# Inverse square roots of the group norm and the two layer norms: an activation-table reciprocal root plus one Newton step

A Trainium2 kernel in raw Bass, reviewed for correctness before it was run.

## The reference

~~~python
import numpy as np
import jax
import jax.numpy as jnp
def _softmax(x, axis=-1):
    return jax.nn.softmax(x, axis=axis)
def _gelu(x):
    return jax.nn.gelu(x, approximate=True)
def _silu(x):
    return jax.nn.silu(x)
def _sigmoid(x):
    return jax.nn.sigmoid(x)
def _layernorm(x, axis=-1, eps=1e-05):
    m = jnp.mean(x, axis=axis, keepdims=True)
    v = jnp.var(x, axis=axis, keepdims=True)
    return (x - m) / jnp.sqrt(v + eps)
def _scatter_add(tgt, idx, src, axis=0):
    return tgt.at[idx].add(src)
def _segment_sum(src, seg, n):
    return jax.ops.segment_sum(src, seg, n)
kernel_name = 'mk_conv_attn_hybrid_d2_conv_nchw128_r2_6cfd5d'
def setup_inputs(seed: int=0):
    np.random.seed(seed)
    _w = jnp.asarray
    def _rec_inputs():
        import jax
        import jax.numpy as jnp
        _gk = jax.random.key(seed)
        x = -0.000929 + 1 * jax.random.normal(jax.random.fold_in(_gk, 1), (2, 64, 32, 32), jnp.float32)
        return x
    x = _rec_inputs()
    def _L0_conv_setup():
        import jax, jax.numpy as jnp
        import numpy as np
        B, C, H, W = (2, 64, 32, 32)
        NUM_HEADS = 8
        GN_GROUPS = 8
        GN_EPS = 1e-05
        key = jax.random.key(seed)
        ks = jax.random.split(key, 11)
        s = 0.02
        return {'x': jax.random.normal(ks[0], (B, C, H, W), dtype=jnp.float32), 'Wq': jax.random.normal(ks[1], (C, C), dtype=jnp.float32) * s, 'bq': jnp.zeros((C,), dtype=jnp.float32), 'Wk': jax.random.normal(ks[2], (C, C), dtype=jnp.float32) * s, 'bk': jnp.zeros((C,), dtype=jnp.float32), 'Wv': jax.random.normal(ks[3], (C, C), dtype=jnp.float32) * s, 'bv': jnp.zeros((C,), dtype=jnp.float32), 'Wo': jax.random.normal(ks[4], (C, C), dtype=jnp.float32) * s, 'bo': jnp.zeros((C,), dtype=jnp.float32), 'gn_w': jnp.ones((C,), dtype=jnp.float32), 'gn_b': jnp.zeros((C,), dtype=jnp.float32)}
    _L0_conv_all = _L0_conv_setup()
    _L0_conv_in = {k: v for k, v in _L0_conv_all.items() if k in ('Wq', 'bq', 'Wk', 'bk', 'Wv', 'bv', 'Wo', 'bo', 'gn_w', 'gn_b')}
    del _L0_conv_all
    def _L1_attn_setup():
        import jax, jax.numpy as jnp
        import numpy as np
        B, N, D = (8, 1024, 64)
        N_LAYER, N_HEAD = (4, 8)
        PARAMS_STD = 0.05
        def _attention(V, Q, Z):
            n = Z.shape[1]
            Attn = jnp.einsum('bni,ij,bmj->bnm', Z, Q, Z)
            values = jnp.einsum('ij,bnj->bni', V, Z)
            return jnp.einsum('bnm,bmi->bni', Attn, values) / n
        key = jax.random.key(seed)
        kz, kv, kq = jax.random.split(key, 3)
        Z = jax.random.normal(kz, (B, N, D), dtype=jnp.float32)
        v_matrix = PARAMS_STD * jax.random.normal(kv, (N_LAYER, N_HEAD, 1, D, D), dtype=jnp.float32)
        q_matrix = PARAMS_STD * jax.random.normal(kq, (N_LAYER, N_HEAD, 1, D, D), dtype=jnp.float32)
        return {'Z': Z, 'v_matrix': v_matrix, 'q_matrix': q_matrix}
    _L1_attn_all = _L1_attn_setup()
    _L1_attn_in = {k: v for k, v in _L1_attn_all.items() if k in ('v_matrix', 'q_matrix')}
    del _L1_attn_all
    def _L1_ffn_setup():
        import jax, jax.numpy as jnp
        import numpy as np
        B, N, D, C, E, K = (8, 4096, 64, 64, 8, 2)
        key = jax.random.key(seed)
        k0, k1, k2 = jax.random.split(key, 3)
        x = jax.random.normal(k0, (B, N, D), dtype=jnp.float32)
        router_w = jax.random.normal(k1, (D, E), dtype=jnp.float32) * 0.05
        router_b = jnp.zeros((E,), dtype=jnp.float32)
        expert_w = jax.random.normal(k2, (E, D, C), dtype=jnp.float32) * (1.0 / np.sqrt(D))
        expert_b = jnp.zeros((E, C), dtype=jnp.float32)
        return {'x': x, 'router_w': router_w, 'router_b': router_b, 'expert_w': expert_w, 'expert_b': expert_b}
    _L1_ffn_all = _L1_ffn_setup()
    _L1_ffn_in = {k: v for k, v in _L1_ffn_all.items() if k in ('router_w', 'router_b', 'expert_w', 'expert_b')}
    del _L1_ffn_all
    return {'x': x, 'L0_conv_Wq': _L0_conv_in['Wq'], 'L0_conv_bq': _L0_conv_in['bq'], 'L0_conv_Wk': _L0_conv_in['Wk'], 'L0_conv_bk': _L0_conv_in['bk'], 'L0_conv_Wv': _L0_conv_in['Wv'], 'L0_conv_bv': _L0_conv_in['bv'], 'L0_conv_Wo': _L0_conv_in['Wo'], 'L0_conv_bo': _L0_conv_in['bo'], 'L0_conv_gn_w': _L0_conv_in['gn_w'], 'L0_conv_gn_b': _L0_conv_in['gn_b'], 'L1_attn_v_matrix': _L1_attn_in['v_matrix'], 'L1_attn_q_matrix': _L1_attn_in['q_matrix'], 'L1_ffn_router_w': _L1_ffn_in['router_w'], 'L1_ffn_router_b': _L1_ffn_in['router_b'], 'L1_ffn_expert_w': _L1_ffn_in['expert_w'], 'L1_ffn_expert_b': _L1_ffn_in['expert_b']}
def reference(x, L0_conv_Wq, L0_conv_bq, L0_conv_Wk, L0_conv_bk, L0_conv_Wv, L0_conv_bv, L0_conv_Wo, L0_conv_bo, L0_conv_gn_w, L0_conv_gn_b, L1_attn_v_matrix, L1_attn_q_matrix, L1_ffn_router_w, L1_ffn_router_b, L1_ffn_expert_w, L1_ffn_expert_b):
    import jax
    import jax.numpy as jnp
    def _L0_conv_ref(x, Wq, bq, Wk, bk, Wv, bv, Wo, bo, gn_w, gn_b):
        import jax, jax.numpy as jnp
        import numpy as np
        B, C, H, W = (2, 64, 32, 32)
        NUM_HEADS = 8
        GN_GROUPS = 8
        GN_EPS = 1e-05
        b, c, h, w = x.shape
        nh = NUM_HEADS
        dh = c // nh
        scale = dh ** (-0.5)
        x_seq = x.reshape(b, c, h * w).transpose(0, 2, 1)
        def proj(W, bias):
            y = jnp.einsum('bnc,dc->bnd', x_seq, W) + bias
            return y.reshape(b, -1, nh, dh).transpose(0, 2, 1, 3)
        q = proj(Wq, bq)
        k = proj(Wk, bk)
        v = proj(Wv, bv)
        attn = jnp.einsum('bhnd,bhmd->bhnm', q, k) * scale
        attn = jax.nn.softmax(attn, axis=-1)
        out = jnp.einsum('bhnm,bhmd->bhnd', attn, v)
        out = out.transpose(0, 2, 1, 3).reshape(b, -1, c)
        out = jnp.einsum('bnc,dc->bnd', out, Wo) + bo
        out = out.transpose(0, 2, 1).reshape(b, c, h, w)
        g = GN_GROUPS
        og = out.reshape(b, g, c // g, h, w)
        mean = jnp.mean(og, axis=(2, 3, 4), keepdims=True)
        var = jnp.var(og, axis=(2, 3, 4), keepdims=True)
        og = (og - mean) * jax.lax.rsqrt(var + GN_EPS)
        normed = og.reshape(b, c, h, w) * gn_w[None, :, None, None] + gn_b[None, :, None, None]
        return normed + x
    def _L1_attn_ref(Z, v_matrix, q_matrix):
        import jax, jax.numpy as jnp
        import numpy as np
        B, N, D = (8, 1024, 64)
        N_LAYER, N_HEAD = (4, 8)
        PARAMS_STD = 0.05
        def _attention(V, Q, Z):
            n = Z.shape[1]
            Attn = jnp.einsum('bni,ij,bmj->bnm', Z, Q, Z)
            values = jnp.einsum('ij,bnj->bni', V, Z)
            return jnp.einsum('bnm,bmi->bni', Attn, values) / n
        n_layer, n_head = (v_matrix.shape[0], v_matrix.shape[1])
        for i in range(n_layer):
            Zi = Z
            residues = jnp.zeros_like(Zi)
            for j in range(n_head):
                Vij = v_matrix[i, j, 0]
                Qij = q_matrix[i, j, 0]
                residues = residues + _attention(Vij, Qij, Zi)
            Z = Zi + residues / n_head
        return Z
    def _L1_ffn_ref(x, router_w, router_b, expert_w, expert_b):
        import jax, jax.numpy as jnp
        import numpy as np
        B, N, D, C, E, K = (8, 4096, 64, 64, 8, 2)
        router_probs = jax.nn.softmax(x @ router_w + router_b, axis=-1)
        top_p, top_i = jax.lax.top_k(router_probs, K)
        top_p = top_p / jnp.sum(top_p, axis=-1, keepdims=True)
        expert_out = jnp.einsum('bnd,edc->bnec', x, expert_w) + expert_b
        gathered = jnp.take_along_axis(expert_out, top_i[..., None], axis=2)
        return jnp.einsum('bnk,bnkc->bnc', top_p, gathered)
    def _gn(v, G=32, eps=1e-05):
        B_, C_, H_, W_ = v.shape
        g = v.reshape(B_, G, C_ // G, H_, W_)
        m = jnp.mean(g, axis=(2, 3, 4), keepdims=True)
        s = jnp.var(g, axis=(2, 3, 4), keepdims=True)
        return ((g - m) / jnp.sqrt(s + eps)).reshape(v.shape)
    def _ln_c(v, eps=1e-06):
        m = jnp.mean(v, axis=1, keepdims=True)
        s = jnp.var(v, axis=1, keepdims=True)
        return (v - m) / jnp.sqrt(s + eps)
    def _ln_t(v, eps=1e-05):
        m = jnp.mean(v, axis=-1, keepdims=True)
        s = jnp.var(v, axis=-1, keepdims=True)
        return (v - m) / jnp.sqrt(s + eps)
    def _to_tokens(v):
        B_, C_, H_, W_ = v.shape
        return v.reshape(B_, C_, H_ * W_).transpose(0, 2, 1)
    def _from_tokens(t, like):
        B_, C_, H_, W_ = like.shape
        return t.transpose(0, 2, 1).reshape(B_, C_, H_, W_)
    x = _L0_conv_ref(x, L0_conv_Wq, L0_conv_bq, L0_conv_Wk, L0_conv_bk, L0_conv_Wv, L0_conv_bv, L0_conv_Wo, L0_conv_bo, L0_conv_gn_w, L0_conv_gn_b)
    t = _to_tokens(x)
    t = t + _L1_attn_ref(_ln_t(t), L1_attn_v_matrix, L1_attn_q_matrix)
    t = t + _L1_ffn_ref(_ln_t(t), L1_ffn_router_w, L1_ffn_router_b, L1_ffn_expert_w, L1_ffn_expert_b)
    x = _from_tokens(t, x)
    return x
_drawn_inputs = setup_inputs
def setup_inputs(seed=0):
    import zlib
    import numpy as np
    out = dict(_drawn_inputs(seed))
    spreads = {'L0_conv_bq': (0.0, 0.8),
     'L0_conv_bk': (0.0, 0.8),
     'L0_conv_bv': (0.0, 0.1),
     'L0_conv_bo': (0.0, 0.1),
     'L0_conv_gn_w': (1.0, 0.2),
     'L0_conv_gn_b': (0.0, 0.1),
     'L1_ffn_router_b': (0.0, 0.1),
     'L1_ffn_expert_b': (0.0, 0.317)}
    factors = {'L0_conv_Wq': 6.742, 'L0_conv_Wk': 8.0, 'L0_conv_Wv': 4.363}
    for name, (base, spread) in spreads.items():
        noise = np.random.default_rng([zlib.crc32(name.encode()), seed]).standard_normal(out[name].shape)
        drawn = base * np.exp(spread * noise) if base else spread * noise
        out[name] = jnp.asarray(drawn.astype(out[name].dtype))
    for name, factor in factors.items():
        out[name] = (out[name] * factor).astype(out[name].dtype)
    return out
~~~

## The kernel before

This version passed the check below.

Parts that the change does not touch are left out, as marked.

~~~python
from contextlib import ExitStack
from concourse import mybir
ALU = mybir.AluOpType
ACT = mybir.ActivationFunctionType
AX_X = mybir.AxisListType.X
AX_XY = mybir.AxisListType.XY
AX_XYZ = mybir.AxisListType.XYZ
F32 = mybir.dt.float32
F32R = mybir.dt.float32r
BF16 = mybir.dt.bfloat16
U32 = mybir.dt.uint32
P = 128
B = 2
C = 64
N = 1024
H = 8
DH = C // H
NH = 512
HALVES = N // NH
TT = N // P
QB = 256
QT = QB // P
PP = H // 2
BLOCKS = [(b, pp, qh) for b in range(B) for pp in range(PP) for qh in range(HALVES)]
UNITS = TT * len(BLOCKS)
HT = NH // P
VW = 32
LAYERS = 4
NHEAD = 8
E = 8
SCALE = float(DH) ** -0.5
EPS = 1e-5
PARTS = 3
HG = 4
MAX_ROW = 96
SPLIT = 2
OPERAND_LOADS = 10
COMBOS = SPLIT * SPLIT
HEAD_AT = 64
TOP_ROW = COMBOS * DH
HALF_ROWS = 64
SCORE_ROWS = TOP_ROW + SPLIT
CHUNKS = (("q", 0), ("k", 0), ("k", 1), ("q", 1))
BY_POOL_CHUNK = 3
WARM_COLS = 256
SMALL_BANK = 3
FIRST_IDLE = 30
TOGETHER = 2
RUNS = UNITS // TOGETHER
RUNS_OF = TT // TOGETHER
PAIRS_OF = 2 * TOGETHER
PHASE = 3
VALUES_LAG = 4
MAX_BANKS = 4
ROWS_AHEAD = 3
LEAD = TT + 2
CATCH_UP = (0, 1)
V_TILES = {2: (0, 1), 5: (1, 3), 6: (3, 5), 7: (5, 7), 8: (7, 8)}
FILL = 8
DIRECT = 2
NORM_LAG = 3
NORM_GROUPS = ((0, 5), (5, 10), (10, 13))
TOKEN_RING = 10
NORM_AFTER = 5
LAST = len(BLOCKS) - 1
LATE = LAST - 2
ATTN_T_BANKS = (6, 0, 4)
ST_BANKS = (4, 5, 6)
WIDE_BANKS = (0, 4, 2)
WIDE_SMALL = 6
PV_BANK = 7
P_RING = 8
IN_REST = 10
IN_GATES = 12
PROJ_BANKS = (1, 3, 2)
CEN_BANKS = (0, 2, 4, 5)
QUARTER = N // P // 4
LN1_ORDER = (2, 3, 0, 1)
PIECES = ((0, 4), (4, 6), (6, 8))
YT_BANKS = (6, 7, 0, 1)
GT_BANKS = (2, 5)
GB_BANKS = (3, 4, 0, 1, 5, 2)
MOE_BANKS = (6, 7)
OUT_PIECES = ((0, NH), (NH, NH + QB), (NH + QB, N))
MOE = [(c, b, k) for c in range(2) for k in range(E // 2) for b in range(B)]
BY_POOL = [i for i in range(B, len(MOE) - B) if i % 3 == 2]
BY_DVE = [i for i in range(len(MOE)) if i not in BY_POOL]
SCALED = 6
def conv_attn_hybrid_kernel(nc, x, wqk, sel, wv, wo, cols, bv_row, vt, q_pairs, router, expw, expb, rb_row, consts, cbf, ones, out):
    with ExitStack() as ctx:
        def sb(name, shape, dt=F32):
            return ctx.enter_context(nc.sbuf_tensor(name, shape, dt))
        def sem(name):
            return ctx.enter_context(nc.semaphore(name))
        parts_dram = nc.dram_tensor("parts_scratch", (B, SPLIT, P, N), F32, kind="Internal").ap()
        psum = ctx.enter_context(nc.psum_tensor("psum", [P, 8, 512], F32))
# ... lines 97 to 194 left out
        S = {n: sem(n) for n in names}
# ... lines 196 to 219 left out
        FIRST_WIDE = min(g for g in range(RUNS) if not max_jobs(g))
        WIDE_PAIR = PAIRS_OF * FIRST_WIDE
# ... lines 222 to 241 left out
        ST_JOBS = [("max_r", 0, 0)]
# ... lines 243 to 272 left out
        def _(sp):
            sp.dma_start(x_sb[:, 0:NH], x[:, 0:NH]).then_inc(S["in_x0"], 16)
            sp.dma_start(consts_sb[:, 0, :], consts[:, 0:P]).then_inc(S["in_eye"], 16)
            sp.dma_start(cols_sb[:], cols).then_inc(S["in_cols"], 16)
            sp.dma_start(x_sb[:, NH:], x[:, NH:]).then_inc(S["in_x1"], 16)
            sp.dma_start(wv_sb[:], wv).then_inc(S["in_v"], 16)
# ... lines 279 to 355 left out
        def _(pe):
# ... lines 357 to 639 left out
            pe.wait_ge(S["off_sq_ready"], 1)
            column(5, avg, off_sq[:], False, True).then_inc(S["var_full"], 1)
            pe.wait_ge(S["neg_mean_ready"], 1)
            for i in (1, 2, 0):
# ... lines 644 to 669 left out
            for l in range(LAYERS):
# ... lines 671 to 688 left out
                if l < LAYERS - 1:
                    by_image(6, gram, w_l).then_inc(S["u_full"], 1)
                    by_image(7, w_l, tt_l if l else eye2_sb).then_inc(S["tt_full"], 1)
                    pe.wait_ge(S["u_ready"], l + 1)
                    by_image(5, w_l, u_l).then_inc(S["gram_full"], 1)
# ... lines 694 to 705 left out
            for i in range(4):
                pe.wait_ge(S["t2_ready"], i // 2 + 1 if i < 3 else 3)
                for t in range(QUARTER * i, QUARTER * (i + 1)):
                    last = nc.tensor.matmul(cen2[:, t, 0:P + B * E], t2[:, t * P:(t + 1) * P], cen_rw[:],
# ... lines 710 to 779 left out
        def _(pool):
# ... lines 781 to 804 left out
            pool.wait_ge(S["rep_act"], len(CHUNKS) + 1)
            nc.gpsimd.tensor_tensor(qop[:, 0, NH:], rep_q1[:], rep_part[:, BY_POOL_CHUNK, :], ALU.add).then_inc(S["rep_pool"], 1)
            chain = [3]
            def link(ins):
                chain[0] += 1
                ins.then_inc(S["pool_chain"], 1)
                pool.wait_ge(S["pool_chain"], chain[0])
            split_done = {}
            def split(first, parts, rest_, last_inc):
# ... lines 814 to 819 left out
            def normalize(blk):
# ... lines 821 to 823 left out
                nc.gpsimd.tensor_tensor(dst.rearrange("p t (h d) -> p t h d", h=2),
                                        o_tok[:, blk % TOKEN_RING, :, 0:DH].rearrange("p (t h) d -> p t h d", h=2),
                                        rden[:, blk % TOKEN_RING, :, :].rearrange("p t (h o) -> p t h o", o=1)
                                        .broadcast_to([P, HT, 2, DH]), ALU.mult).then_inc(S["normed"], 1)
            for blk in range(len(BLOCKS)):
                for first, end in divided_at(blk):
# ... lines 830 to 833 left out
                if blk < DIRECT or blk == LAST:
# ... lines 835 to 838 left out
                    top = wide[:, :, :, TOP_ROW:TOP_ROW + 1]
                    link(nc.gpsimd.tensor_copy(top, value))
                    nc.gpsimd.tensor_tensor(wide[:, :, :, TOP_ROW + 1:TOP_ROW + 2], value, top.bitcast(F32),
                                            ALU.subtract).then_inc(S["max_split"], 1)
                else:
                    if blk >= DIRECT + 2:
                        pool.wait_ge(S["st_full"], st_index["max_t", blk - 2, 0] + 1)
                    value = negmax[:, i, :].rearrange("p (h t) -> p h t", h=2)
                    top, low = (max_part[:, i, :, k, :] for k in range(SPLIT))
                    link(nc.gpsimd.tensor_copy(top.bitcast(F32R), value))
                    nc.gpsimd.tensor_tensor(low.bitcast(F32R), value, top, ALU.subtract).then_inc(S["max_split"], 1)
                pool.wait_ge(S["max_split"], blk + 1)
                if blk == 0:
# ... lines 852 to 854 left out
                    nc.gpsimd.tensor_tensor(v_at, v_at,
                                            bv_sb[:].rearrange("p (o h d) -> p o h d", o=1, d=DH).broadcast_to([P, TT, B * H, DH]),
                                            ALU.add).then_inc(S["v_ready"], 1)
                    pool.wait_ge(S["v_ready"], 1)
                if blk == DIRECT:
# ... lines 860 to 862 left out
                    pool.wait_ge(S["gate_zeroed"], 1)
                for hf in range(HALVES if blk == 1 else 0):
                    at = slice(hf * NH, (hf + 1) * NH)
                    pool.wait_ge(S["st_done"], st_index["qk", hf, 0] + 1)
                    link(nc.gpsimd.tensor_copy(part[0][:, 1, at].bitcast(F32R), rest[:, 1, at]))
                    nc.gpsimd.tensor_tensor(part[1][:, 1, at].bitcast(F32R), rest[:, 1, at], part[0][:, 1, at],
                                            ALU.subtract).then_inc(S["parts1"], 1)
# ... lines 870 to 872 left out
                if blk == 11:
                    pool.wait_ge(S["in_eye"], 16)
                    pool.wait_ge(S["in_rest"], 16 * IN_REST)
                    nc.gpsimd.tensor_tensor(off_avg, ident, neg_avg, ALU.add).then_inc(S["off_avg_ready"], 1)
                    pool.wait_ge(S["in_gates"], 16 * IN_GATES)
                    split(expb_sb[:], [expb_part[:, s, :] for s in range(3)], expb_rest[:], "expb_split")
            for n, i in enumerate(BY_POOL):
# ... lines 880 to 885 left out
                nc.gpsimd.tensor_tensor(scaled[:, i % SCALED, :], gate_copy[:, n % 2, :],
                                        yt2[:, b, c * NH:(c + 1) * NH], ALU.mult).then_inc(S["scaled_pool"], 1)
                pool.wait_ge(S["scaled_pool"], n + 1)
        @block.scalar
        def _(act):
            act.dma_start(wqk_sb[:, 0, :], wqk[:, 0, :]).then_inc(S["in_w"], 16)
            act.wait_ge(S["warm"], 1)
            nc.scalar.activation(warm[:, 1:2], warm[:, 0:1], ACT.Exp).then_inc(S["warm"], 1)
            act.wait_ge(S["w_rep_zero"], 1)
            act.wait_ge(S["in_w"], 16)
            for i in range(2):
                nc.scalar.activation(rep_rows(w_rep, 1, i), head_weights(1, i), ACT.Copy).then_inc(S["k_rep_ready"], 1)
            def first_part(i, first, end):
                what, hf = CHUNKS[i]
                w = int(what == "k")
                nc.scalar.activation(rep_part[:, i, first:end].bitcast(F32R), psum[:, 4 + i, first:end], ACT.Identity,
                                     bias=rep_cols[:, 4 + w:5 + w], scale=rep_cols[:, 2 + w:3 + w]).then_inc(S["rep_act"], 1)
            act.wait_ge(S["rep_cols_ready"], 2)
            act.wait_ge(S["rep_full"], 2)
# ... lines 905 to 911 left out
            nc.scalar.activation(rep_q1[:], psum[:, 4 + BY_POOL_CHUNK, :], ACT.Identity,
                                 bias=rep_cols[:, 0:1]).then_inc(S["rep_act"], 1)
            act.wait_ge(S["in_cols"], 16)
            for hf in range(HALVES):
                act.wait_ge(S["qk_full"], hf + 1)
                at = slice(hf * NH, (hf + 1) * NH)
                nc.scalar.activation(part[0][:, 0, at].bitcast(F32R), psum[:, 4 + hf, :], ACT.Identity,
                                     bias=cols_sb[:, 0:1]).then_inc(S["parts0_in"], 1)
                nc.scalar.activation(rest[:, 0, at], psum[:, 4 + hf, :], ACT.Identity,
                                     bias=cols_sb[:, 0:1]).then_inc(S["parts0_in"], 1)
            act.wait_ge(S["zeroed_v"], 1)
            for hf in range(2):
# ... lines 924 to 930 left out
                    act.wait_ge(S["late_t_full"], 1)
                elif blk >= 2:
                    act.wait_ge(S["st_full"], st_index["out_t", blk - 2, 0] + 1)
                nc.scalar.activation(o_sb[:, blk % 2, :], psum[:, PV_BANK, 0:QB], ACT.Copy).then_inc(S["o_copied"], 1)
            for q, (kind, n, h) in enumerate(ST_JOBS):
                act.wait_ge(S["st_full"], q + 1)
                bank = st_banks(q)[0]
                if kind == "unit":
                    act.wait_ge(S["pv_done"], n - P_RING + 1)
                    last = nc.scalar.activation(probs[:, n % P_RING, :, :], psum[:, bank:bank + 2, :], ACT.Exp, scale=SCALE)
                elif kind == "scores":
                    if n >= P_RING:
                        act.wait_ge(S["pv_done"], n - P_RING + 1)
                    last = nc.scalar.activation(probs[:, n % P_RING, h, :], psum[:, bank, :], ACT.Exp, scale=SCALE)
                elif kind == "max_r":
                    b, pp, qh = BLOCKS[n]
                    for i in range(2):
                        at = HEAD_AT * i + TOP_ROW
                        last = nc.scalar.activation(qop[at:at + SPLIT, b * PP + pp, qh * NH:(qh + 1) * NH],
                                                    psum[at:at + SPLIT, bank, :], ACT.Copy)
                        if i == 0:
                            last.then_inc(S["first_row_in"], 1)
                elif kind == "max_t":
                    if n >= DIRECT + 2:
                        act.wait_ge(mrow_in[n % 2], 32 * ((n - DIRECT) // 2))
                    last = nc.scalar.activation(max_row[:, n % 2, :], psum[0:SPLIT * 2 * HT, bank, 0:P], ACT.Copy)
                elif kind == "qk":
                    last = nc.scalar.activation(rest[:, 1, n * NH:(n + 1) * NH], psum[:, bank, :], ACT.Identity,
                                                bias=cols_sb[:, 0:1])
                else:
                    if n >= TOKEN_RING:
                        act.wait_ge(S["normed"], n + 1 - TOKEN_RING)
                    last = nc.scalar.activation(o_tok[:, n % TOKEN_RING, :, :],
                                                psum[:, bank, 0:QT * P].rearrange("p (a v) -> p a v", v=VW)[:, :, 0:DH + 1],
                                                ACT.Copy)
                last.then_inc(S["st_done"], 1)
                if q in copies_behind:
                    copy_output(copies_behind[q])
            copy_output(LAST)
            nc.scalar.activation(warm[:, 1:2], warm[:, 0:1], ACT.Sqrt).then_inc(S["warm"], 1)
            act.wait_ge(S["attn_t_full"], 3)
            first, end = PIECES[2]
            nc.scalar.activation(attn_t[:, first * P:end * P], psum[:, ATTN_T_BANKS[2], 0:(end - first) * P],
                                 ACT.Copy).then_inc(S["attn_t_by_act"], 1)
            act.wait_ge(S["crw_full"], 1)
            nc.scalar.activation(cen_rw[:, P:], psum[:, 6, 0:B * E], ACT.Copy).then_inc(S["crw_ready"], 1)
            def roots(i, n):
                act.wait_ge(S["var_ready"], i)
                nc.scalar.activation(root[:, 0:n], ssq[:, 0:n], ACT.Sqrt, bias=eps_col[:], scale=1.0 / C).then_inc(S["root_ready"], 1)
            act.wait_ge(S["off_full"], 1)
            nc.scalar.activation(off_sq[:], psum[:, 4, 0:1], ACT.Square).then_inc(S["off_sq_ready"], 1)
            act.wait_ge(S["eps_ready"], 1)
            act.wait_ge(S["var_full"], 1)
            nc.scalar.activation(root[:, 0:1], psum[:, 5, 0:1], ACT.Sqrt, bias=eps_col[:]).then_inc(S["root_ready"], 1)
            for n, i in enumerate(LN1_ORDER):
                act.wait_ge(S["cen1_full"], n + 1)
                nc.scalar.activation(sq[:, QUARTER * i:QUARTER * (i + 1), :],
                                     psum[:, CEN_BANKS[i], 0:QUARTER * P].rearrange("p (t c) -> p t c", c=P),
                                     ACT.Square).then_inc(S["sq1_ready"], 1)
            roots(1, TT * B)
            for l in range(LAYERS):
                act.wait_ge(S["gv_full"], 2 * l + 1)
                for k in range(0, NHEAD // 2, 2):
                    nc.scalar.activation(gv[:, 0, k:k + 2, :],
                                         psum[:, 7, k * C:(k + 2) * C].rearrange("p (j c) -> p j c", c=C),
                                         ACT.Copy).then_inc(S["gv_act"], 1)
                act.wait_ge(S["tt_full"], l + 1)
                nc.scalar.activation(tt_l[:] if l < LAYERS - 1 else tt_f[:], psum[:, 7, 0:C],
                                     ACT.Copy).then_inc(S["tt_ready"], 1)
                if l < 2:
                    act.wait_ge(S["zt_full"], l + 1)
                    nc.scalar.activation(z_t[:, l * NH:(l + 1) * NH], psum[:, PROJ_BANKS[l], :], ACT.Copy).then_inc(S["zt_ready"], 1)
            for i in range(4):
                act.wait_ge(S["cen2_full"], i + 1)
                at = slice(QUARTER * i, QUARTER * (i + 1))
                nc.scalar.activation(sq[:, at, :], cen2[:, at, 0:P], ACT.Square).then_inc(S["sq2_ready"], 1)
            roots(2, TT * B)
            nc.scalar.activation(warm[:, 1:2], warm[:, 0:1], ACT.Exp).then_inc(S["warm"], 1)
            act.wait_ge(S["logits_read"], 1)
            for t in range(TT):
                if t == TT - 3:
                    act.wait_ge(S["delta_ready"], 1)
                    nc.scalar.activation(ed[:], dlt[:], ACT.Exp).then_inc(S["exp2_ready"], 1)
                for b in range(B):
                    nc.scalar.activation(y[:, t, b, :, :],
                                         cen2[:, t:t + 1, b * C:(b + 1) * C].broadcast_to([P, 2, C]), ACT.Copy,
                                         scale=rstd[:, t * B + b:t * B + b + 1]).then_inc(S["y_ready"], 1)
            for i in range(4):
                c, b = divmod(i, 2)
                act.wait_ge(S["yt_full"], i + 1)
                nc.scalar.activation(yt2[:, b, c * NH:(c + 1) * NH], psum[:, YT_BANKS[i], :],
                                     ACT.Copy).then_inc(S["yt_ready"], 1)
            act.wait_ge(S["gt_full"], 2)
# ... lines 1024 to 1032 left out
        def _(dve):
            V = nc.vector
            chain = [0]
            def link(ins):
                chain[0] += 1
                ins.then_inc(S["dve_chain"], 1)
                dve.wait_ge(S["dve_chain"], chain[0])
            V.memset(idle[:].bitcast(U32), 0).then_inc(S["idle_ready"], 1)
            V.memset(warm[:], 0.0).then_inc(S["warm"], 1)
            V.memset(w_rep[:], 0.0).then_inc(S["w_rep_zero"], 1)
            V.memset(fill[:, 0, :], 1.0).then_inc(S["fill_ready"], 1)
            V.memset(tops[:], 0.0).then_inc(S["tops_zero"], 1)
            V.memset(eps_col[:], EPS).then_inc(S["eps_ready"], 1)
            dve.wait_ge(S["w_rep_zero"], 1)
            dve.wait_ge(S["in_w"], 16)
# ... lines 1048 to 1055 left out
            by_row = ident.rearrange("p (i r d) -> p i r d", i=2, d=DH)
            V.tensor_reduce(rep_cols[:, 2:3], by_head[:, :, 2 * DH:4 * DH], AX_XY, ALU.add,
                            negate=True).then_inc(S["marks_ready"], 1)
            V.tensor_reduce(rep_cols[:, 3:4], by_row[:, :, 1:4:2, :], AX_XYZ, ALU.add,
                            negate=True).then_inc(S["marks_ready"], 1)
            dve.wait_ge(S["tops_zero"], 1)
            V.tensor_reduce(tops[:, 1:2], by_head[:, :, TOP_ROW:SCORE_ROWS], AX_XY, ALU.add).then_inc(S["marks_ready"], 1)
            dve.wait_ge(S["marks_ready"], 3)
            dve.wait_ge(S["small_full"], 1)
            V.tensor_tensor(rep_cols[:, 4:5], psum[:, SMALL_BANK, 0:1], rep_cols[:, 2:3], ALU.mult).then_inc(S["rep_cols_ready"], 1)
            V.scalar_tensor_tensor(out=rep_cols[:, 5:6], in0=psum[:, SMALL_BANK, 1:2], scalar=tops[:, 1:2],
                                   in1=rep_cols[:, 3:4], op0=ALU.add, op1=ALU.mult).then_inc(S["rep_cols_ready"], 1)
            V.tensor_tensor(rep_cols[:, 0:2], psum[:, SMALL_BANK, 0:2], tops[:], ALU.add).then_inc(S["rep_cols_ready"], 1)
            dve.wait_ge(S["rep_full"], 1)
            dve.wait_ge(S["rep_cols_ready"], 1)
            V.tensor_scalar(rep_part[:, 0, 0:QB].bitcast(F32R), psum[:, 4, 0:QB], rep_cols[:, 2:3], rep_cols[:, 4:5],
                            ALU.mult, ALU.add).then_inc(S["rep_part_ready"], 1)
            dve.wait_ge(S["rep_cols_ready"], 3)
            dve.wait_ge(S["rep_part_ready"], 1)
            def second_part(i, first, end):
                what, hf = CHUNKS[i]
                w = int(what == "k")
                V.scalar_tensor_tensor(out=(kop if w else qop)[:, 0, hf * NH + first:hf * NH + end],
                                       in0=psum[:, 4 + i, first:end], scalar=rep_cols[:, w:w + 1],
                                       in1=rep_part[:, i, first:end], op0=ALU.add, op1=ALU.add).then_inc(S["rep_dve"], 1)
            second_part(0, 0, QB)
            dve.wait_ge(S["rep_act"], 1)
# ... lines 1083 to 1087 left out
            def denominators(blk):
                for first, end in divided_at(blk):
                    dve.wait_ge(S["st_done"], st_index["out_t", end - 1, 0] + 1)
                    at = slice(first % TOKEN_RING, first % TOKEN_RING + end - first)
                    if end > TOKEN_RING:
                        dve.wait_ge(S["normed"], end - TOKEN_RING)
                    V.reciprocal(rden[:, at, :, :].rearrange("p k t h -> p k (t h)"),
                                 o_tok[:, at, :, DH]).then_inc(S["rden_ready"], end - first)
            def both_halves(blk):
# ... lines 1097 to 1120 left out
            def divided(blk, bank):
                b, pp, qh = BLOCKS[blk]
                o = psum[:, bank, 0:QT * P].rearrange("p (t h v) -> p t h v", t=HT, h=2)
                link(V.reciprocal(rden[:, blk % TOKEN_RING, :, :], o[:, :, :, DH]))
                return V.tensor_tensor(attn[:, qh * HT:(qh + 1) * HT, b, pp * 2 * DH:(pp + 1) * 2 * DH]
                                       .rearrange("p t (h d) -> p t h d", h=2), o[:, :, :, 0:DH],
                                       rden[:, blk % TOKEN_RING, :, :].rearrange("p t (h o) -> p t h o", o=1)
                                       .broadcast_to([P, HT, 2, DH]), ALU.mult)
            def late_normalize(blk):
                dve.wait_ge(S["late_t_full"], blk - LATE + 1)
                dve.wait_ge(S["normed"], blk + 1 - TOKEN_RING)
                divided(blk, WIDE_SMALL).then_inc(S["late_normed"], 1)
            late_copy(LATE)
            dve.wait_ge(S["late_rows_full"], 1)
            b, pp, qh = BLOCKS[LAST]
            for h in range(2):
                at = HEAD_AT * h + TOP_ROW
                V.tensor_copy(qop[at:at + SPLIT, b * PP + pp, qh * NH:(qh + 1) * NH],
                              psum[at:at + SPLIT, WIDE_SMALL, :]).then_inc(S["late_row_in"], 1)
            late_normalize(LATE)
            late_copy(LATE + 1)
            dve.wait_ge(S["rep_full"], len(CHUNKS))
            dve.wait_ge(S["qk_full"], HALVES)
            dve.wait_ge(S["v_full"], 2)
            dve.wait_ge(S["st_full"], st_index["qk", 1, 0] + 1)
            V.tensor_scalar(x_sb[:], x_sb[:], cols_sb[:, 3:4], None, ALU.add).then_inc(S["x_shifted"], 1)
            late_normalize(LATE + 1)
            def copy_channels(i):
                first, end = PIECES[i]
                dve.wait_ge(S["attn_t_full"], i + 1)
                V.tensor_copy(attn_t[:, first * P:end * P],
                              psum[:, ATTN_T_BANKS[i], 0:(end - first) * P]).then_inc(S["attn_t_copied"], 1)
            def statistics(i):
                first, end = PIECES[i]
                dve.wait_ge(S["proj_full"], i + 1)
                for n in range(first // QT, end // QT):
                    at = n * QB - first * P
                    last = V.bn_stats(bn[:, n, :], psum[:, PROJ_BANKS[i], at:at + QB])
                return last
            copy_channels(0)
            dve.wait_ge(S["last_full"], 1)
            dve.wait_ge(S["normed"], LAST + 1 - TOKEN_RING)
            divided(LAST, ATTN_T_BANKS[1]).then_inc(S["last_normed"], 1)
            copy_channels(1)
            statistics(0)
            statistics(1)
            link(statistics(2))
            V.bn_aggr(mv[:], bn[:].rearrange("p a b -> p (a b)")).then_inc(S["mean_ready"], 1)
            dve.wait_ge(S["mean_full"], 1)
            V.tensor_copy(neg_mean[:], psum[:, 0, 0:1]).then_inc(S["neg_mean_ready"], 1)
            def reciprocal_root(i, variance, scale, out, n):
                v, y0, w = var_eps[:, 0:n], root[:, 0:n], newton[:, 0:n]
                if i == 0:
                    dve.wait_ge(S["root_ready"], 1)
                    V.reciprocal(y0, y0).then_inc(S["dve_chain"], 1)
                    chain[0] += 1
                    V.tensor_scalar(v, variance, scale, EPS, ALU.mult, ALU.add).then_inc(S["dve_chain"], 1)
                    chain[0] += 1
                    dve.wait_ge(S["dve_chain"], chain[0])
                else:
                    link(V.tensor_scalar(v, variance, scale, EPS, ALU.mult, ALU.add))
                    dve.wait_ge(S["root_ready"], i + 1)
                    link(V.reciprocal(y0, y0))
                link(V.tensor_tensor(w, y0, y0, ALU.mult))
                link(V.scalar_tensor_tensor(out=w, in0=w, scalar=-0.5, in1=v, op0=ALU.mult, op1=ALU.mult))
                return V.scalar_tensor_tensor(out=out, in0=w, scalar=1.5, in1=y0, op0=ALU.add, op1=ALU.mult)
            link(reciprocal_root(0, psum[:, 5, 0:1], 1.0, grstd[:], 1))
            link(V.tensor_tensor(gain[:], grstd[:], cols_sb[:, 2:3], ALU.mult))
            dve.wait_ge(S["x_shifted"], 1)
            for i in LN1_ORDER:
                at = slice(i * QB, (i + 1) * QB)
                piece = i - 1 if i >= 2 else 0
                dve.wait_ge(S["centred"], (3, 1, 2)[piece])
                V.scalar_tensor_tensor(out=t1[:, at], in0=psum[:, PROJ_BANKS[piece], at.start - PIECES[piece][0] * P:at.stop - PIECES[piece][0] * P],
                                       scalar=gain[:], in1=x_sb[:, at], op0=ALU.mult, op1=ALU.add).then_inc(S["t1_ready"], 1)
            def token_rstd(norm):
                for n, i in enumerate(LN1_ORDER if norm == 1 else range(4)):
                    dve.wait_ge(S[f"sq{norm}_ready"], n + 1)
                    last = V.tensor_reduce(ssq[:, 4 * i:4 * i + 4],
                                           sq[:, QUARTER * i:QUARTER * (i + 1), :].rearrange("p t (b c) -> p (t b) c", b=B),
                                           AX_X, ALU.add)
                last.then_inc(S["var_ready"], 1)
                dve.wait_ge(S["var_ready"], norm)
                return reciprocal_root(norm, ssq[:], 1.0 / C, rstd[:], TT * B)
            link(token_rstd(1))
            for i in range(4):
                V.tensor_tensor(z[:, QUARTER * i:QUARTER * (i + 1), :].rearrange("p t (b c) -> p t b c", b=B),
                                psum[:, CEN_BANKS[i], 0:QUARTER * P].rearrange("p (t b c) -> p t b c", b=B, c=C),
                                rstd[:, 4 * i:4 * i + 4].rearrange("p (t b o) -> p t b o", b=B, o=1)
                                .broadcast_to([P, QUARTER, B, C]), ALU.mult).then_inc(S["z_ready"], 1)
            dve.wait_ge(S["gram0_full"], 1)
            V.tensor_copy(gram[:], psum[:, 6, 0:C]).then_inc(S["gram_ready"], 1)
            for l in range(LAYERS):
                dve.wait_ge(S["gv_full"], 2 * l + 2)
                for k in range(0, NHEAD // 2, 2):
                    V.tensor_copy(gv[:, 1, k:k + 2, :],
                                  psum[:, 5, k * C:(k + 2) * C].rearrange("p (j c) -> p j c", c=C)).then_inc(S["gv_dve"], 1)
                dve.wait_ge(S["m_full"], l + 1)
                V.tensor_scalar(w_l[:], psum[:, 4, 0:C], 1.0 / (N * NHEAD), None, ALU.mult).then_inc(S["w_ready"], 1)
                if l < LAYERS - 1:
                    dve.wait_ge(S["u_full"], l + 1)
                    V.tensor_copy(u_l[:], psum[:, 6, 0:C]).then_inc(S["u_ready"], 1)
                    dve.wait_ge(S["gram_full"], l + 1)
                    V.tensor_copy(gram[:], psum[:, 5, 0:C]).then_inc(S["gram_ready"], 1)
            for first, size in ((0, NH), (NH, QB), (NH + QB, QB)):
                dve.wait_ge(S["attn2_full"], first // NH + 1)
                V.tensor_tensor(t2[:, first:first + size], psum[:, first // NH, first % NH:first % NH + size],
                                t1[:, first:first + size], ALU.add).then_inc(S["t2_ready"], 1)
            token_rstd(2).then_inc(S["rstd_ready"], 1)
            dve.wait_ge(S["rstd_ready"], 1)
            G8 = TT * B // 2
            def halves(step):
                for c in range(2):
                    dve.wait_ge(S["dve_chain"], chain[0] - 1)
                    chain[0] += 1
                    step(c).then_inc(S["dve_chain"], 1)
            def of(v, c):
                return v[:, c * G8:(c + 1) * G8]
            def over_e(v, c):
                return of(v, c).rearrange("p (a o) -> p a o", o=1).broadcast_to([P, G8, E])
            def over_tokens(v):
                return v[:].rearrange("p (o e) -> p o e", o=1).broadcast_to([P, G8, E])
            dve.wait_ge(S["in_rest"], 16 * IN_REST)
            V.tensor_tensor(lg[:].rearrange("p (t b) e -> p t b e", b=B),
                            cen2[:, :, P:P + B * E].rearrange("p t (b e) -> p t b e", b=B),
                            rstd[:].rearrange("p (t b o) -> p t b o", b=B, o=1).broadcast_to([P, TT, B, E]),
                            ALU.mult).then_inc(S["logits_read"], 1)
            dve.wait_ge(S["logits_read"], 1)
            halves(lambda c: V.tensor_tensor(of(lg, c), of(lg, c), over_tokens(rb_sb), ALU.add))
            def largest_of(logits, largest):
                halves(lambda c: V.tensor_reduce(of(largest, c), of(logits, c), AX_X, ALU.max))
            def weigh_places(logits, largest):
                halves(lambda c: V.tensor_tensor(of(cand, c), of(logits, c), over_e(largest, c), ALU.is_equal))
                halves(lambda c: V.tensor_tensor(of(cand, c), of(cand, c), over_tokens(weight_sb), ALU.mult))
                halves(lambda c: V.tensor_reduce(of(pick, c), of(cand, c), AX_X, ALU.max))
            def one_hot(hot):
# ... lines 1257 to 1260 left out
            halves(lambda c: V.scalar_tensor_tensor(out=of(lg2, c), in0=of(hot1, c), scalar=-3e38, in1=of(lg, c),
                                                    op0=ALU.mult, op1=ALU.add))
            largest_of(lg2, m2)
            dve.wait_ge(S["dve_chain"], chain[0])
            V.tensor_tensor(dlt[:], m2[:], m1[:], ALU.subtract).then_inc(S["delta_ready"], 1)
            weigh_places(lg2, m2)
            dve.wait_ge(S["exp2_ready"], 1)
            V.tensor_scalar(gate1[:], ed[:], 1.0, None, ALU.add).then_inc(S["share_ready"], 1)
            one_hot(hot2)
            dve.wait_ge(S["share_ready"], 1)
            V.reciprocal(gate1[:], gate1[:]).then_inc(S["share_ready"], 1)
            halves(lambda c: V.tensor_tensor(of(hot2, c), of(hot2, c), over_e(ed, c), ALU.mult))
            halves(lambda c: V.tensor_tensor(of(gates, c), of(hot1, c), of(hot2, c), ALU.add))
            dve.wait_ge(S["share_ready"], 2)
            halves(lambda c: V.tensor_tensor(of(gates, c), of(gates, c), over_e(gate1, c), ALU.mult))
            dve.wait_ge(S["gate_zeroed"], 1)
            def by_tile(v, c):
# ... lines 1278 to 1283 left out
            for c in range(2):
                dve.wait_ge(S["dve_chain"], chain[0] - 1 + c)
                V.tensor_tensor(gp(2, c), by_tile(gate_rest, c), gp(1, c), ALU.subtract).then_inc(S["gate_split"], 1)
            dve.wait_ge(S["gt_full"], 1)
            V.tensor_copy(gate_t[:, 0:NH], psum[:, GT_BANKS[0], 0:NH // 2].bitcast(BF16)).then_inc(S["gt0_ready"], 1)
            for n, i in enumerate(BY_DVE):
# ... lines 1290 to 1294 left out
                V.tensor_tensor(scaled[:, i % SCALED, :], psum[:, GB_BANKS[i % len(GB_BANKS)], :],
                                yt2[:, b, c * NH:(c + 1) * NH], ALU.mult).then_inc(S["scaled_dve"], 1)
                if i == BY_DVE[-3]:
                    dve.wait_ge(S["moe_done"], len(MOE) // 2)
                    V.tensor_tensor(res[:, 0:NH], psum[:, MOE_BANKS[0], :], t2[:, 0:NH], ALU.add).then_inc(S["out_done"], 1)
            dve.wait_ge(S["moe_done"], len(MOE))
            for first, end in OUT_PIECES[1:]:
                V.tensor_tensor(res[:, first:end], psum[:, MOE_BANKS[1], first - NH:end - NH], t2[:, first:end],
                                ALU.add).then_inc(S["out_done"], 1)
def kernel(**inputs):
    import numpy as np
# ... lines 1306 to 1321 left out
    cols = np.stack([by_channel(get["bq"], get["bk"])[:, 0]] + [np.tile(get[n], B) for n in ("bo", "gn_w", "gn_b")], 1)
    bv_row = np.broadcast_to(np.tile(get["bv"], B), (P, P))
    v, q = get["attn_v_matrix"][:, :, 0], get["attn_q_matrix"][:, :, 0]
    by_parity = v.reshape(LAYERS, NHEAD // 2, 2, C, C)
    vt = np.tile(by_parity.transpose(4, 0, 2, 1, 3).reshape(C, LAYERS, 2, NHEAD // 2 * C), (B, 1, 1, 1))
# ... lines 1327 to 1330 left out
    expb[:3 * B * E] = np.tile(diag(get["ffn_expert_b"]), (3, 1))
# ... lines 1332 to 1336 left out
    consts = np.concatenate([eye, centre, -avg, avg, diag(np.ones((C, C), f32)), eye * (N * NHEAD),
                             np.broadcast_to(np.arange(E, 0, -1, dtype=f32), (P, E)), np.tile(np.eye(C, dtype=f32), (B, 1))], 1)
# ... lines 1339 to 1356 left out
    for name, a in dict(x=x, wqk=wqk, sel=take.astype(bf), wv=diag(get["Wv"].T.copy()), wo=diag(get["Wo"].T.copy()), cols=cols, bv_row=bv_row, vt=vt,
# ... lines 1358 to 1361 left out
        args.append(nc.dram_tensor(f"in_{name}", a.shape, mybir.dt.from_np(a.dtype), kind="ExternalInput").ap())
    args.append(nc.dram_tensor("out", (P, N), F32, kind="ExternalOutput").ap())
# ... lines 1364 to 1367 left out
~~~

## The change

The three normalisations need 1/sqrt(variance + eps). The earlier code took a Sqrt on ScalarE, a reciprocal on VectorE and then a Newton step. This version has ScalarE produce the reciprocal root directly with `ACT.Abs_reciprocal_sqrt`, so the VectorE reciprocal disappears, and VectorE prepares `-0.5 * (variance + eps)` while ScalarE works. For the group norm the column form also folds the Newton step into fewer instructions, using a per-partition scalar.

~~~diff
--- before.py
+++ after.py
@@ -966,23 +966,23 @@
                 last.then_inc(S["st_done"], 1)
                 if q in copies_behind:
                     copy_output(copies_behind[q])
             copy_output(LAST)
-            nc.scalar.activation(warm[:, 1:2], warm[:, 0:1], ACT.Sqrt).then_inc(S["warm"], 1)
+            act.wait_ge(S["eps_ready"], 1)
+            nc.scalar.activation(warm[:, 1:2], eps_col[:], ACT.Abs_reciprocal_sqrt).then_inc(S["warm"], 1)
             act.wait_ge(S["attn_t_full"], 3)
             first, end = PIECES[2]
             nc.scalar.activation(attn_t[:, first * P:end * P], psum[:, ATTN_T_BANKS[2], 0:(end - first) * P],
                                  ACT.Copy).then_inc(S["attn_t_by_act"], 1)
             act.wait_ge(S["crw_full"], 1)
             nc.scalar.activation(cen_rw[:, P:], psum[:, 6, 0:B * E], ACT.Copy).then_inc(S["crw_ready"], 1)
             def roots(i, n):
                 act.wait_ge(S["var_ready"], i)
-                nc.scalar.activation(root[:, 0:n], ssq[:, 0:n], ACT.Sqrt, bias=eps_col[:], scale=1.0 / C).then_inc(S["root_ready"], 1)
+                nc.scalar.activation(root[:, 0:n], ssq[:, 0:n], ACT.Abs_reciprocal_sqrt, bias=eps_col[:], scale=1.0 / C).then_inc(S["root_ready"], 1)
             act.wait_ge(S["off_full"], 1)
             nc.scalar.activation(off_sq[:], psum[:, 4, 0:1], ACT.Square).then_inc(S["off_sq_ready"], 1)
-            act.wait_ge(S["eps_ready"], 1)
             act.wait_ge(S["var_full"], 1)
-            nc.scalar.activation(root[:, 0:1], psum[:, 5, 0:1], ACT.Sqrt, bias=eps_col[:]).then_inc(S["root_ready"], 1)
+            nc.scalar.activation(root[:, 0:1], psum[:, 5, 0:1], ACT.Abs_reciprocal_sqrt, bias=eps_col[:]).then_inc(S["root_ready"], 1)
             for n, i in enumerate(LN1_ORDER):
                 act.wait_ge(S["cen1_full"], n + 1)
                 nc.scalar.activation(sq[:, QUARTER * i:QUARTER * (i + 1), :],
                                      psum[:, CEN_BANKS[i], 0:QUARTER * P].rearrange("p (t c) -> p t c", c=P),
@@ -1167,26 +1167,21 @@
             link(statistics(2))
             V.bn_aggr(mv[:], bn[:].rearrange("p a b -> p (a b)")).then_inc(S["mean_ready"], 1)
             dve.wait_ge(S["mean_full"], 1)
             V.tensor_copy(neg_mean[:], psum[:, 0, 0:1]).then_inc(S["neg_mean_ready"], 1)
-            def reciprocal_root(i, variance, scale, out, n):
-                v, y0, w = var_eps[:, 0:n], root[:, 0:n], newton[:, 0:n]
-                if i == 0:
-                    dve.wait_ge(S["root_ready"], 1)
-                    V.reciprocal(y0, y0).then_inc(S["dve_chain"], 1)
-                    chain[0] += 1
-                    V.tensor_scalar(v, variance, scale, EPS, ALU.mult, ALU.add).then_inc(S["dve_chain"], 1)
-                    chain[0] += 1
-                    dve.wait_ge(S["dve_chain"], chain[0])
-                else:
-                    link(V.tensor_scalar(v, variance, scale, EPS, ALU.mult, ALU.add))
-                    dve.wait_ge(S["root_ready"], i + 1)
-                    link(V.reciprocal(y0, y0))
-                link(V.tensor_tensor(w, y0, y0, ALU.mult))
-                link(V.scalar_tensor_tensor(out=w, in0=w, scalar=-0.5, in1=v, op0=ALU.mult, op1=ALU.mult))
-                return V.scalar_tensor_tensor(out=out, in0=w, scalar=1.5, in1=y0, op0=ALU.add, op1=ALU.mult)
-            link(reciprocal_root(0, psum[:, 5, 0:1], 1.0, grstd[:], 1))
-            link(V.tensor_tensor(gain[:], grstd[:], cols_sb[:, 2:3], ALU.mult))
+            def reciprocal_roots(norm):
+                link(V.tensor_scalar(var_eps[:], ssq[:], -0.5 / C, -0.5 * EPS, ALU.mult, ALU.add))
+                dve.wait_ge(S["root_ready"], norm + 1)
+                link(V.tensor_tensor(newton[:], root[:], root[:], ALU.mult))
+                link(V.tensor_tensor(newton[:], newton[:], var_eps[:], ALU.mult))
+                return V.scalar_tensor_tensor(out=rstd[:], in0=newton[:], scalar=1.5, in1=root[:], op0=ALU.add, op1=ALU.mult)
+            v, y0, w = var_eps[:, 0:1], root[:, 0:1], newton[:, 0:1]
+            dve.wait_ge(S["var_full"], 1)
+            link(V.tensor_scalar(v, psum[:, 5, 0:1], EPS, -0.5, ALU.add, ALU.mult))
+            dve.wait_ge(S["root_ready"], 1)
+            link(V.scalar_tensor_tensor(out=w, in0=y0, scalar=v, in1=y0, op0=ALU.mult, op1=ALU.mult))
+            link(V.scalar_tensor_tensor(out=w, in0=w, scalar=1.5, in1=y0, op0=ALU.add, op1=ALU.mult))
+            link(V.tensor_tensor(gain[:], w, cols_sb[:, 2:3], ALU.mult))
             dve.wait_ge(S["x_shifted"], 1)
             for i in LN1_ORDER:
                 at = slice(i * QB, (i + 1) * QB)
                 piece = i - 1 if i >= 2 else 0
@@ -1200,9 +1195,9 @@
                                            sq[:, QUARTER * i:QUARTER * (i + 1), :].rearrange("p t (b c) -> p (t b) c", b=B),
                                            AX_X, ALU.add)
                 last.then_inc(S["var_ready"], 1)
                 dve.wait_ge(S["var_ready"], norm)
-                return reciprocal_root(norm, ssq[:], 1.0 / C, rstd[:], TT * B)
+                return reciprocal_roots(norm)
             link(token_rstd(1))
             for i in range(4):
                 V.tensor_tensor(z[:, QUARTER * i:QUARTER * (i + 1), :].rearrange("p t (b c) -> p t b c", b=B),
                                 psum[:, CEN_BANKS[i], 0:QUARTER * P].rearrange("p (t b c) -> p t b c", b=B, c=C),
~~~

## The check

The check is the build for the chip, then a run in the instruction-level simulator with its race detector on. The run must end, and the outputs must be finite and agree with the reference within bounds. The ways it can end:

A. it passes
B. a data race: two accesses to the same memory (SBUF, PSUM or DRAM) that nothing orders, a PSUM bank conflict among them
C. a semaphore race: a wait that different increments can meet, or an increment or clear that is not ordered with a wait and can change what the wait sees
D. deadlock or hang: instructions wait on each other for ever, whether the build finds the cycle, the simulator stops, or the run times out
E. NaN or inf turns up in an output or on the way
F. wrong values: finite, but they differ from the reference by more than the check allows
G. a read of memory that was never written or still holds another tile's data, or an access out of bounds
H. the build refuses the kernel: no space, an operand or instruction that the hardware rules do not allow, or a check of the builder such as low-precision accumulation
I. the chip stops the program with an error

## The review, before the run

**PSUM bank 5, group-norm variance (least trusted).** PE writes the column with `column(5, avg, off_sq[:], False, True).then_inc(S["var_full"], 1)`. There are now two independent readers.
- ScalarE: `act.wait_ge(S["var_full"], 1)`, then the `Abs_reciprocal_sqrt` activation from `psum[:, 5, 0:1]`.
- VectorE: `dve.wait_ge(S["var_full"], 1)`, then `V.tensor_scalar(v, psum[:, 5, 0:1], EPS, -0.5, ...)`.

Both are released by the same increment, on the same 128 partitions and the same bank. The first wait that orders VectorE after ScalarE is `dve.wait_ge(S["root_ready"], 1)`, and it comes after the VectorE read. Nothing orders ScalarE after that read either.

VectorE is idle at this point: after `neg_mean` it only waits for `var_full`. The two reads therefore start almost together.

The Trainium skill's PSUM page counts a ScalarE read against a VectorE read of one bank and quadrant as a collision, even though no data hazard exists.

The old code closed this. Its `i == 0` branch waited for `root_ready` before `V.tensor_scalar(v, variance, ...)`, while the SBUF cases computed `v` before that wait. Elsewhere the kernel orders such read pairs too. ScalarE waits for `logits_read` before reading `cen2` for `y`, although `y` needs only `rstd`, and the mean, offset and variance columns sit in banks 0, 4 and 5.

**Reuse of bank 5 by `cen1`.** PE needs `t1_ready` for that. VectorE reaches it only after its linked read of `v` and after `root_ready` 1, so both readers are finished. Safe.

**`root`.** ScalarE rewrites it in `roots(1)` after `var_ready` 1 and in `roots(2)` after `var_ready` 2. VectorE's earlier readers are linked before it issues those increments. Safe.

**`root_ready` counts.** The increments are 1 (group norm), 2 and 3. The waits are 1 and `norm + 1`, which is 2 and 3. They match.

**`dve_chain`.** Every new intermediate goes through `link`, which bumps `chain[0]` and waits. The final instruction is linked for norm 1 and carries `rstd_ready` for norm 2. Later users of `chain[0]` stay consistent.

**`var_eps` and `newton`.** Group-norm column 0 is fully consumed, through linked instructions, before `reciprocal_roots` overwrites all columns. Safe.

**`eps_col`, `warm` and hang risk.** The `eps_ready` wait moved ahead of the new warm-up read of `eps_col`. It was posted by an early VectorE memset, so it neither hangs nor reads unwritten memory. The warm-up input is 1e-5, so its result is finite. `warm` keeps the same number of increments.

**Algebra, group norm.** `v = -0.5(var + eps)`, `w = (y0*v)*y0`, then `(w + 1.5)*y0`. This is the right Newton step, and `gain` uses `w` in place of `grstd`.

**Algebra, layer norms.** `ssq * (-0.5/C) - 0.5*EPS`, times `root²`, plus 1.5, times `root`. This is correct, and one step repairs a modest table error.

**Shapes.** `root[:]`, `newton[:]` and `var_eps[:]` replace `[:, 0:n]` with n = 16. Their allocations are in the omitted lines, but 16 columns is the natural size.

**Builder.** The skill's ScalarE page warns about `Rsqrt` and `Reciprocal`, not about this function. A refusal of `Abs_reciprocal_sqrt` is a small remaining risk.

The one suspicion that no line closes is the pair of unordered reads of bank 5.

A 0.19, B 0.70, C 0.01, D 0.01, E 0.01, F 0.02, G 0.01, H 0.04, I 0.01

Forecast: B

## The result

The version failed with a data race.

~~~text
PsumBankConflict: PSUM bank conflict (core 0): Activation READ(psum) and the earlier DVE READ(psum) both use PSUM bank 5, partitions 0-31, and nothing orders them: the earlier instruction is DVE instruction #316 and engine Activation is only synchronized with DVE instructions through #314. Two engines may not access one 2048-byte PSUM bank within the same 32-partition quadrant at the same time, reads included and whether or not their bytes overlap (here partitions 0-127 on DVE and 0-127 on Activation): the bank is one single-ported RAM per partition and the hardware does not arbitrate. On trn2 the NEFF runs to completion and NRT reports TRAINIUM_NC_ERROR_TYPE_PSUM_COLLISION (NRT_EXEC_COMPLETED_WITH_ERR, code 1004), a colliding read can return corrupted data and a colliding Activation or DVE write is mostly dropped; measured for every pairing of a PE write, an Activation read or write and a DVE read or write in one block, clean across quadrants and across banks. Order the two with a semaphore wait, or put them on different banks. (neuron-cc's scheduler fences such pairs, in a pass concourse does not run; Tile serializes the accesses to each PSUM bank.)
Prior Instruction I-4512 : DVE TensorScalarPtr wait:S[var_full]>=1 out=[dt.float32@var_eps_set:[[16, 128], [1, 1]]] in=[dt.float32@psum_set+2560:[[4096, 128], [1, 1]], 0.00001, -0.5] op0=AluOpType.add reverse0=False op1=AluOpType.mult reverse1=False apply_transpose=False is_tensor_scalar_addr=False is_scalar_tensor_tensor=False is_tensor_tensor_scan=False negate_second_output=False  update:S[dve_chain]++1
Current Instruction I-3780 : ACT Activation wait:S[var_full]>=1 out=[dt.float32@root_set:[[16, 128], [1, 1]]] in=[dt.float32@psum_set+2560:[[4096, 128], [1, 1]], dt.float32@eps_col_set:[[1, 128], [1, 1]], 1, 0] func=ActivationFunctionType.Abs_reciprocal_sqrt  update:S[root_ready]++1
~~~

## The repair

A later version passed the same check. Against the failing version:

~~~diff
--- before.py
+++ after.py
@@ -1168,25 +1168,26 @@
             V.bn_aggr(mv[:], bn[:].rearrange("p a b -> p (a b)")).then_inc(S["mean_ready"], 1)
             dve.wait_ge(S["mean_full"], 1)
             V.tensor_copy(neg_mean[:], psum[:, 0, 0:1]).then_inc(S["neg_mean_ready"], 1)
             def reciprocal_roots(norm):
                 link(V.tensor_scalar(var_eps[:], ssq[:], -0.5 / C, -0.5 * EPS, ALU.mult, ALU.add))
                 dve.wait_ge(S["root_ready"], norm + 1)
                 link(V.tensor_tensor(newton[:], root[:], root[:], ALU.mult))
                 link(V.tensor_tensor(newton[:], newton[:], var_eps[:], ALU.mult))
                 return V.scalar_tensor_tensor(out=rstd[:], in0=newton[:], scalar=1.5, in1=root[:], op0=ALU.add, op1=ALU.mult)
-            v, y0, w = var_eps[:, 0:1], root[:, 0:1], newton[:, 0:1]
-            dve.wait_ge(S["var_full"], 1)
-            link(V.tensor_scalar(v, psum[:, 5, 0:1], EPS, -0.5, ALU.add, ALU.mult))
+            y0, w, h = root[:, 0:1], newton[:, 0:1], newton[:, 1:2]
             dve.wait_ge(S["root_ready"], 1)
-            link(V.scalar_tensor_tensor(out=w, in0=y0, scalar=v, in1=y0, op0=ALU.mult, op1=ALU.mult))
-            link(V.scalar_tensor_tensor(out=w, in0=w, scalar=1.5, in1=y0, op0=ALU.add, op1=ALU.mult))
-            link(V.tensor_tensor(gain[:], w, cols_sb[:, 2:3], ALU.mult))
+            V.scalar_tensor_tensor(out=w, in0=y0, scalar=-0.5, in1=y0, op0=ALU.mult, op1=ALU.mult).then_inc(S["dve_chain"], 1)
+            V.tensor_tensor(h, y0, cols_sb[:, 2:3], ALU.mult).then_inc(S["dve_chain"], 1)
+            chain[0] += 2
+            dve.wait_ge(S["dve_chain"], chain[0] - 1)
+            link(V.scalar_tensor_tensor(out=w, in0=psum[:, 5, 0:1], scalar=EPS, in1=w, op0=ALU.add, op1=ALU.mult))
+            link(V.scalar_tensor_tensor(out=gain[:], in0=w, scalar=1.5, in1=h, op0=ALU.add, op1=ALU.mult))
             dve.wait_ge(S["x_shifted"], 1)
             for i in LN1_ORDER:
                 at = slice(i * QB, (i + 1) * QB)
                 piece = i - 1 if i >= 2 else 0
                 dve.wait_ge(S["centred"], (3, 1, 2)[piece])
                 V.scalar_tensor_tensor(out=t1[:, at], in0=psum[:, PROJ_BANKS[piece], at.start - PIECES[piece][0] * P:at.stop - PIECES[piece][0] * P],
                                        scalar=gain[:], in1=x_sb[:, at], op0=ALU.mult, op1=ALU.add).then_inc(S["t1_ready"], 1)
             def token_rstd(norm):
                 for n, i in enumerate(LN1_ORDER if norm == 1 else range(4)):
~~~

## Why

After the change, two engines read the group-norm variance column, `psum[:, 5, 0:1]`, on the strength of one semaphore. PE writes the column and posts `column(5, avg, off_sq[:], False, True).then_inc(S["var_full"], 1)`.

ScalarE does `act.wait_ge(S["var_full"], 1)` and then its `ACT.Abs_reciprocal_sqrt` activation from that column. VectorE does `dve.wait_ge(S["var_full"], 1)` and then `link(V.tensor_scalar(v, psum[:, 5, 0:1], EPS, -0.5, ALU.add, ALU.mult))`. The one increment releases both.

`var_full` orders each reader after PE's write. It does not order the readers against each other. On VectorE, `dve.wait_ge(S["root_ready"], 1)` would place it after ScalarE's read, but it stands one line too late. On ScalarE, nothing ahead of its own read waits for the VectorE read.

The tool's two instructions are exactly these. Both carry `wait:S[var_full]>=1`, and both read `psum_set+2560`. That is element 5 × 512 of the row, the first column of bank 5. The ranges are "partitions 0-127 on DVE and 0-127 on Activation", so the quadrants overlap.

The message says ScalarE "is only synchronized with DVE instructions through #314", while the read is #316. This fits the code. PE posts `var_full` before its `pe.wait_ge(S["neg_mean_ready"], 1)`, so even the `neg_mean` copy just ahead of the read is not covered. Which instructions the numbers 314 and 315 name is not printed.

Neither access writes, so this is no data dependence. It is a conflict over a single-ported bank, which the message counts "reads included".

The version before the change was ordered. Its `i == 0` branch did `dve.wait_ge(S["root_ready"], 1)` ahead of both `V.reciprocal(y0, y0)` and `V.tensor_scalar(v, variance, ...)`. The `else` branch computed `v` before that wait, harmlessly, because its variance was `ssq` in SBUF. The change gave the PSUM case the early order of the SBUF case.

In the repair, VectorE's read moves behind ScalarE's:
- the `dve.wait_ge(S["var_full"], 1)` and the early `V.tensor_scalar` are gone;
- `dve.wait_ge(S["root_ready"], 1)` is now the first step of the block;
- the only VectorE read of the column is `link(V.scalar_tensor_tensor(out=w, in0=psum[:, 5, 0:1], scalar=EPS, in1=w, ...))`, which follows it.

`root_ready` is incremented by ScalarE's activation itself when it completes, so ScalarE's read is over before VectorE's begins. This cures the conflict rather than hiding it.

The rest is rearrangement. The Newton step becomes `w = -0.5*y0*y0`, then `(var + EPS)*w`, then `(w + 1.5)*h` with `h = y0*gn_w`. The column `h = newton[:, 1:2]`, the folding of the gain, and the `chain[0] += 2` bookkeeping do not bear on the conflict. The two instructions ahead of the PSUM read work on SBUF operands.

A smaller repair would be to move `dve.wait_ge(S["root_ready"], 1)` above the `V.tensor_scalar` and leave the rest (not run).

The repaired version keeps `Abs_reciprocal_sqrt` and `reciprocal_roots` and passes, so the new activation and the layer-norm algebra meet the check. The evidence does not settle how often the two reads would actually overlap in time.

## On a chip

Yes, if the two reads overlap. The Trainium skill's PSUM page reports ScalarE-read with VectorE-read of one bank and quadrant raising `PSUM_COLLISION` (status 1004) in every overlapping run measured, mostly with wrong data, which here could spoil the variance or its root and so the group-norm gain. Those runs used 16 back-to-back accesses per engine, so how often two single-column reads would collide is not shown.

## The review in hindsight

The review was right in letter and in place. The deciding step was to list the readers of bank 5 and ask what orders them: "Both are released by the same increment, on the same 128 partitions and the same bank." It then checked the remaining waits in both directions. VectorE's `root_ready` wait comes after its read, and ScalarE has no wait on that read.

Comparing with the removed `i == 0` branch confirmed it, since that branch had kept the PSUM variance read behind `root_ready`. Counting a read against a read as a conflict mattered as well; a search for write hazards alone would have passed this code.

One step was looser than it sounded: "The two reads therefore start almost together." No timing was worked out for that. The tool's complaint needs none, because it rests on the missing order alone.

## What to carry to other kernels

When a change lets an engine start earlier by waiting on the producer's semaphore instead of another consumer's, list every access to that PSUM bank by another engine. That one increment orders both engines after the writer but does not order them against each other, and on one bank and quadrant even two unordered reads by different engines conflict. When special-case branches are merged or rewritten, ask what the special case protected. Here the PSUM operand had to wait for `root_ready`, while the SBUF operands did not.
